# Half-width scheduling of the routed expert matmuls between recurrence steps, with regrouped tiles and a narrower state-space matmul

A Trainium2 kernel in raw Bass, reviewed for correctness before it was run.

## The reference

~~~python
import numpy as np
import jax
import jax.numpy as jnp
def _softmax(x, axis=-1):
    return jax.nn.softmax(x, axis=axis)
def _gelu(x):
    return jax.nn.gelu(x, approximate=True)
def _silu(x):
    return jax.nn.silu(x)
def _sigmoid(x):
    return jax.nn.sigmoid(x)
def _layernorm(x, axis=-1, eps=1e-05):
    m = jnp.mean(x, axis=axis, keepdims=True)
    v = jnp.var(x, axis=axis, keepdims=True)
    return (x - m) / jnp.sqrt(v + eps)
def _scatter_add(tgt, idx, src, axis=0):
    return tgt.at[idx].add(src)
def _segment_sum(src, seg, n):
    return jax.ops.segment_sum(src, seg, n)
kernel_name = 'mk_adaln_d1_jaxref_r8_7c14a1'
def setup_inputs(seed: int=0):
    np.random.seed(seed)
    _w = jnp.asarray
    def _L0_attn_setup():
        import jax, jax.numpy as jnp
        import numpy as np
        DIM, SSM, RNN = (128, 64, 128)
        key = jax.random.key(seed)
        ks = jax.random.split(key, 16)
        s = 0.02
        B, N = (8, 256)
        return {'x': jax.random.normal(ks[0], (B, N, DIM), jnp.float32), 'A': jax.random.normal(ks[1], (SSM, SSM), jnp.float32) * s, 'Bw': jax.random.normal(ks[2], (SSM, DIM), jnp.float32) * s, 'Bb': jnp.zeros((SSM,), jnp.float32), 'Cw': jax.random.normal(ks[3], (DIM, SSM), jnp.float32) * s, 'Cb': jnp.zeros((DIM,), jnp.float32), 'Dw': jax.random.normal(ks[4], (DIM, DIM), jnp.float32) * s, 'Db': jnp.zeros((DIM,), jnp.float32), 'W_ih': jax.random.normal(ks[5], (3 * RNN, DIM), jnp.float32) * s, 'b_ih': jnp.zeros((3 * RNN,), jnp.float32), 'W_hh': jax.random.normal(ks[6], (3 * RNN, RNN), jnp.float32) * s, 'b_hh': jnp.zeros((3 * RNN,), jnp.float32), 'proj_w': jax.random.normal(ks[7], (DIM, RNN), jnp.float32) * s, 'proj_b': jnp.zeros((DIM,), jnp.float32), 'gate_w': jax.random.normal(ks[8], (2, DIM), jnp.float32) * s, 'gate_b': jnp.zeros((2,), jnp.float32)}
    _L0_attn_in = _L0_attn_setup()
    def _L0_ffn_setup():
        import jax, jax.numpy as jnp
        import numpy as np
        B, S, H, E, DFF = (4, 512, 128, 8, 512)
        key = jax.random.key(seed)
        k0, k1, k2, k3 = jax.random.split(key, 4)
        hidden_states = jax.random.normal(k0, (B, S, H), dtype=jnp.float32)
        gate_w = jax.random.normal(k1, (E, H), dtype=jnp.float32) * 0.02
        w1 = jax.random.normal(k2, (E, H, DFF), dtype=jnp.float32) * 0.02
        b1 = jnp.zeros((E, DFF), dtype=jnp.float32)
        w2 = jax.random.normal(k3, (E, DFF, H), dtype=jnp.float32) * 0.02
        b2 = jnp.zeros((E, H), dtype=jnp.float32)
        return {'hidden_states': hidden_states, 'gate_w': gate_w, 'w1': w1, 'b1': b1, 'w2': w2, 'b2': b2}
    _L0_ffn_in = _L0_ffn_setup()
    _L0_c = _w((lambda *s: np.random.randn(*s).astype(np.float32) * 0.05)(8, 128))
    _L0_wmod = _w((lambda *s: np.random.randn(*s).astype(np.float32) * 0.05)(128, 6 * 128) * 128 ** (-0.5))
    _d = {'L0_attn_x': _L0_attn_in['x'], 'L0_attn_A': _L0_attn_in['A'], 'L0_attn_Bw': _L0_attn_in['Bw'], 'L0_attn_Bb': _L0_attn_in['Bb'], 'L0_attn_Cw': _L0_attn_in['Cw'], 'L0_attn_Cb': _L0_attn_in['Cb'], 'L0_attn_Dw': _L0_attn_in['Dw'], 'L0_attn_Db': _L0_attn_in['Db'], 'L0_attn_W_ih': _L0_attn_in['W_ih'], 'L0_attn_b_ih': _L0_attn_in['b_ih'], 'L0_attn_W_hh': _L0_attn_in['W_hh'], 'L0_attn_b_hh': _L0_attn_in['b_hh'], 'L0_attn_proj_w': _L0_attn_in['proj_w'], 'L0_attn_proj_b': _L0_attn_in['proj_b'], 'L0_attn_gate_w': _L0_attn_in['gate_w'], 'L0_attn_gate_b': _L0_attn_in['gate_b'], 'L0_ffn_gate_w': _L0_ffn_in['gate_w'], 'L0_ffn_w1': _L0_ffn_in['w1'], 'L0_ffn_b1': _L0_ffn_in['b1'], 'L0_ffn_w2': _L0_ffn_in['w2'], 'L0_ffn_b2': _L0_ffn_in['b2'], 'L0_c': _L0_c, 'L0_wmod': _L0_wmod}
    _x0 = _d['L0_attn_x']
    _d['L0_attn_x'] = jax.random.normal(jax.random.fold_in(jax.random.key(seed), 1), (8, 512, 128), dtype=_x0.dtype)
    del _x0
    return _d
def reference(L0_attn_x, L0_attn_A, L0_attn_Bw, L0_attn_Bb, L0_attn_Cw, L0_attn_Cb, L0_attn_Dw, L0_attn_Db, L0_attn_W_ih, L0_attn_b_ih, L0_attn_W_hh, L0_attn_b_hh, L0_attn_proj_w, L0_attn_proj_b, L0_attn_gate_w, L0_attn_gate_b, L0_ffn_gate_w, L0_ffn_w1, L0_ffn_b1, L0_ffn_w2, L0_ffn_b2, L0_c, L0_wmod):
    def _L0_attn_ref(x, A, Bw, Bb, Cw, Cb, Dw, Db, W_ih, b_ih, W_hh, b_hh, proj_w, proj_b, gate_w, gate_b):
        import jax, jax.numpy as jnp
        import numpy as np
        DIM, SSM, RNN = (128, 64, 128)
        B, N, D = x.shape
        R = W_hh.shape[1]
        bx = jnp.einsum('bnd,sd->bns', x, Bw) + Bb
        dx = jnp.einsum('bnd,ed->bne', x, Dw) + Db
        gx = jax.nn.sigmoid(jnp.einsum('bnd,gd->bng', x, gate_w) + gate_b)
        ih = jnp.einsum('bnd,rd->bnr', x, W_ih) + b_ih
        bx_t = jnp.swapaxes(bx, 0, 1)
        dx_t = jnp.swapaxes(dx, 0, 1)
        gx_t = jnp.swapaxes(gx, 0, 1)
        ih_t = jnp.swapaxes(ih, 0, 1)
        h_ssm0 = jnp.zeros((B, A.shape[0]), x.dtype)
        h_rnn0 = jnp.zeros((B, R), x.dtype)
        def step(carry, inp):
            h_ssm, h_rnn = carry
            bxt, dxt, gxt, iht = inp
            h_ssm = jax.nn.silu(h_ssm @ A.T + bxt)
            y_ssm = h_ssm @ Cw.T + Cb + dxt
            hh = h_rnn @ W_hh.T + b_hh
            i_r, i_z, i_n = jnp.split(iht, 3, axis=-1)
            h_r, h_z, h_n = jnp.split(hh, 3, axis=-1)
            r = jax.nn.sigmoid(i_r + h_r)
            z = jax.nn.sigmoid(i_z + h_z)
            n = jnp.tanh(i_n + r * h_n)
            h_rnn = (1.0 - z) * n + z * h_rnn
            y_rnn = h_rnn @ proj_w.T + proj_b
            fused = gxt[:, :1] * y_ssm + gxt[:, 1:2] * y_rnn
            return ((h_ssm, h_rnn), fused)
        _, out = jax.lax.scan(step, (h_ssm0, h_rnn0), (bx_t, dx_t, gx_t, ih_t))
        return jnp.swapaxes(out, 0, 1)
    def _L0_ffn_ref(hidden_states, gate_w, w1, b1, w2, b2):
        import jax, jax.numpy as jnp
        import numpy as np
        B, S, H, E, DFF = (4, 512, 128, 8, 512)
        b, s, h = hidden_states.shape
        x = hidden_states.reshape(-1, h)
        gate_logits = x @ gate_w.T
        gate_probs = jax.nn.softmax(gate_logits, axis=-1)
        expert_idx = jnp.argmax(gate_probs, axis=-1)
        expert_w = jnp.take_along_axis(gate_probs, expert_idx[:, None], axis=1)[:, 0]
        out = jnp.zeros_like(x)
        n_experts = w1.shape[0]
        for e in range(n_experts):
            ye = jax.nn.relu(x @ w1[e] + b1[e]) @ w2[e] + b2[e]
            sel = (expert_idx == e)[:, None]
            out = out + jnp.where(sel, ye * expert_w[:, None], 0.0)
        return out.reshape(b, s, h)
    x = L0_attn_x
    mod = (_silu(L0_c) @ L0_wmod).reshape(L0_c.shape[0], 6, 1, -1)
    sa, ca, ga, sb, cb, gb = (mod[:, 0], mod[:, 1], mod[:, 2], mod[:, 3], mod[:, 4], mod[:, 5])
    ga = (2 * (ga >= 0) - 1) * jnp.maximum(jnp.abs(ga), 0.25)
    gb = (2 * (gb >= 0) - 1) * jnp.maximum(jnp.abs(gb), 0.25)
    h = _layernorm(x, axis=-1) * (1 + ca) + sa
    x = x + ga * _L0_attn_ref(h, L0_attn_A, L0_attn_Bw, L0_attn_Bb, L0_attn_Cw, L0_attn_Cb, L0_attn_Dw, L0_attn_Db, L0_attn_W_ih, L0_attn_b_ih, L0_attn_W_hh, L0_attn_b_hh, L0_attn_proj_w, L0_attn_proj_b, L0_attn_gate_w, L0_attn_gate_b)
    h = _layernorm(x, axis=-1) * (1 + cb) + sb
    x = x + gb * _L0_ffn_ref(h, L0_ffn_gate_w, L0_ffn_w1, L0_ffn_b1, L0_ffn_w2, L0_ffn_b2)
    return x
_drawn_inputs = setup_inputs
def setup_inputs(seed=0):
    import zlib
    import numpy as np
    out = dict(_drawn_inputs(seed))
    spreads = {'L0_attn_Bb': (0.0, 0.8),
     'L0_attn_Cb': (0.0, 0.571),
     'L0_attn_Db': (0.0, 0.614),
     'L0_attn_b_ih': (0.0, 0.8),
     'L0_attn_b_hh': (0.0, 0.8),
     'L0_attn_proj_b': (0.0, 0.582),
     'L0_attn_gate_b': (0.0, 0.8),
     'L0_ffn_b1': (0.0, 0.8),
     'L0_ffn_b2': (0.0, 0.8)}
    factors = {'L0_attn_A': 8.0,
     'L0_attn_Bw': 8.0,
     'L0_attn_Cw': 8.0,
     'L0_attn_W_ih': 8.0,
     'L0_attn_W_hh': 8.0,
     'L0_attn_proj_w': 8.0,
     'L0_attn_gate_w': 8.0,
     'L0_ffn_gate_w': 8.0,
     'L0_ffn_w1': 8.0,
     'L0_ffn_w2': 8.0}
    for name, (base, spread) in spreads.items():
        noise = np.random.default_rng([zlib.crc32(name.encode()), seed]).standard_normal(out[name].shape)
        drawn = base * np.exp(spread * noise) if base else spread * noise
        out[name] = jnp.asarray(drawn.astype(out[name].dtype))
    for name, factor in factors.items():
        out[name] = (out[name] * factor).astype(out[name].dtype)
    return out
~~~

## The kernel before

This version passed the check below.

Parts that the change does not touch are left out, as marked.

~~~python
import concourse.bass as bass
from concourse import mybir
from contextlib import ExitStack
F32 = mybir.dt.float32
BF16 = mybir.dt.bfloat16
I32 = mybir.dt.int32
U32 = mybir.dt.uint32
ALU = mybir.AluOpType
ACT = mybir.ActivationFunctionType
AX = mybir.AxisListType
P = 128
B = 8
T = 16
NT = 32
SSM = 64
E = 8
FC = 4
EPS = 1e-5
BANK = 512
COLS = 64
S_WIDE = 128
KB = 3
W_HH, W_IH, W_B, W_DG = 0, 3 * P, 6 * P, 7 * P
W_PROJ = W_DG + P + 2
W_ROUTE = W_PROJ + P
W_MOD = W_ROUTE + E
W_ALL = W_MOD + 6 * P
BI_ALL = 2 * P + 2
CB_N, CB_IH, CB_HH = 0, 2, 5
CB_ALL = 8
C_ID, C_SCORE = 0, P
C_ALL = C_SCORE + E
Y_S, Y_G, Y_R = 0, P, P + 2
SEED_STEPS = 5
WG_R, WG_Z, WG_N, WG_M = 0, P, 2 * P, 3 * P
WG_PARTS = 4
BIAS_STEPS = 9
SIZE = [6, 7, 7, 6, 5]
NG = len(SIZE)
FIRST = [sum(SIZE[:k]) for k in range(NG)]
GMAX = max(SIZE)
SMAX = GMAX + E - 1
SLOT0 = [sum(SIZE[:k]) + k * (E - 1) for k in range(NG + 1)]
NSLOT = SLOT0[NG]
ORDER = [("slot", n) for n in range(SLOT0[NG - 1])]
for i in range(SIZE[-1] + E - 1):
    ORDER.append(("slot", SLOT0[NG - 1] + i))
    if i % 4 == 3 and i // 4 < 2:
        ORDER.append(("expert", i // 4))
ORDER += [("expert", e) for e in range(sum(what == "expert" for what, _ in ORDER), E)]
SLOT_OF = {i: n for i, (what, n) in enumerate(ORDER) if what == "slot"}
EXPERT_OF = {i: n for i, (what, n) in enumerate(ORDER) if what == "expert"}
DISPATCH_STEPS = 10
PLACE_STEPS = 5
ROUTE_STEPS = 6
BLOCKS = -(-(E * GMAX + E - 1) // FC) * FC
NBUF = 7
ND = 4
RING = 12
NO = 4
W_EXP = 2 * FC * P + FC + P
ENDED = (2, 2, 0, 0, 0, 0, 0, 0, 0, 1, 1, 0, 0, 0, 1, 0)
NEXT = (0, 0, 0, 0, 0, 0, 0, 1, 1, 0, 0, 1, 1, 1, 0, 0)
ROOM = 2
PICK = ("ABCXD", "BDCAX")
DVE_COST = (270, 215)
DVE_ROOM = (0, 0, 0, 215, 0, 270, 270, 0, 215, 0, 0, 0, 0, 270, 270, 215)
DVE_EARLY = {2: 15, 4: 15, 9: 23, 10: 23}
ACT_ROOM = (1, 1, 1, 1, 2, 1, 2, 1, 1, 1, 2, 2, 1, 1, 2, 2)
def taken(u):
    return (ENDED[u % T] if u >= T else 0) + (NEXT[u % T] if u < (NT - 1) * T else 0)
def group_of_tile(j):
    return max(k for k in range(NG) if FIRST[k] <= j)
FIXED0 = SLOT0[NG - 1]
EXTRA0 = FIXED0 + E
def fixed_expert(n):
    return n - FIXED0 if FIXED0 <= n < EXTRA0 else None
def turn(n):
    return n if n < FIXED0 else n - E
def slot_of_turn(q):
    return q if q < FIXED0 else q + E
def group_of_slot(n):
    return max(k for k in range(NG) if SLOT0[k] <= n)
def last_tile(k):
    return FIRST[k] + SIZE[k] - 1
NS = FIRST[-1] + SIZE[-1]
def place_at(j, n):
# ... lines 88 to 90 left out
def dispatch_at(k, n):
    at = (last_tile(k) + 2) * T
    return at + (2 + n if at < NT * T else 13 + n // 2)
def scatter_at(j):
    return (j + 2) * T + (4 if j + 2 < NT else 0)
def rows_at(k):
    return dispatch_at(k, DISPATCH_STEPS - 1) + 1
def order_of_units(k):
    first, end = SLOT0[k], SLOT0[k + 1] if k < NG - 1 else len(ORDER)
    todo = [("X", first, 0)]
    for n in range(first, end):
        todo += [("A", n, 0), ("A", n, 1)]
        if n > first:
            todo += [("B", n - 1, 0), ("B", n - 1, 1)]
        if k == NG - 1 and n + 1 in SLOT_OF:
            todo += [("X", n + 1, 0)]
        todo += [("C", n, 0), ("C", n, 1)]
        if k < NG - 1 and n + 1 < end:
            todo += [("X", n + 1, 0)]
        todo += [("D", n, 0), ("D", n, 1)]
    return todo + [("B", end - 1, 0), ("B", end - 1, 1)]
def schedule():
    at, on_act, ready, act_ops, dve_used, relu_open = {}, set(), {}, {}, {}, set()
    def may(event, u, place):
        return event in ready and ready[event] <= (u, place)
    def ok(unit, u, place, first):
        kind, n, h = unit
        new = n == first
        if kind == "X":
            return new or may(("C", n - 1, 0), u, place)
        if kind == "A":
            return may(("X", n, 0), u, place) and (new or (may(("C", n - 1, h), u, place) and ("D", n - 1, h) in ready))
        if kind == "C":
            return may(("A", n, h), u, place) and ("A", n, 1) in ready and (new or ("B", n - 1, h) in ready)
        if kind == "D":
            return may(("A", n, h), u, place) and (new or may(("B", n - 1, 1), u, place))
        return may(("C", n, h), u, place) and ("D", n, 1) in ready
    def dve_room(u):
        return 270 if u // T < DVE_EARLY.get(u % T, 0) else DVE_ROOM[u % T]
    def home(unit, u, place):
        kind, n, h = unit
        if kind == "D" or unit[0::2] == ("B", 0):
            return "PE"
        if (kind == "B" or kind != "X" and h) and dve_used.get(u, 0) + DVE_COST[kind == "B"] <= dve_room(u):
            return "DVE"
        if kind != "B" and act_ops.get(u + (place > 0), 0) < ACT_ROOM[(u + (place > 0)) % T]:
            return "ACT"
        return None
    u = 0
    for k in range(NG - 1):
        first, end = SLOT0[k], SLOT0[k + 1]
        head = {"X": [], "A": [], "B": [], "C": [], "D": []}
        for unit in order_of_units(k):
            head[unit[0]].append(unit)
        u = max(rows_at(k) + 4, u)
        while any(head.values()) and u < NT * T:
            place = 0
            while place < ROOM - taken(u):
                for kind in PICK[place > 0]:
                    unit = head[kind][0] if head[kind] else None
                    where = home(unit, u, place) if unit and ok(unit, u, place, first) else None
                    if where:
                        break
                else:
                    break
                head[kind].pop(0)
                at.setdefault(u, []).append(unit)
                ready[unit] = (u, place + 1)
                if where == "ACT":
                    act_ops[u + (place > 0)] = act_ops.get(u + (place > 0), 0) + 1
                    ready[unit] = (u + (place > 0) + 1, 0)
                    if unit[2]:
                        on_act.add(unit)
                if where == "DVE":
                    dve_used[u] = dve_used.get(u, 0) + DVE_COST[kind == "B"]
                    ready[unit] = (u + 1, 1)
                if kind in "AC" and unit[2]:
                    relu_open.update(range(u, ready[unit][0] + ready[unit][1]))
                place += 1
            u += 1
    def room(u):
        return 3 if u < NT * T + T else 2
    u, used = NT * T, 0
    for k in range(NG):
        if k < NG - 1 and rows_at(k) + 4 > u:
            u, used = rows_at(k) + 4, 0
        for i, what in enumerate(order_of_units(k)):
            if what in ready:
                continue
            if i == 1:
                u, used = u + 1, 0
            while used >= room(u):
                u, used = u + 1, 0
            at.setdefault(u, []).append(what)
            used += 1
            if k < NG - 1 and what[0] in "AC" and what[2]:
                on_act.add(what)
    return at, on_act, relu_open
def pre_steps():
    pre, rstd = {}, {}
    for j in range(1, NT):
        at = (j - 1) * T
        steps = (at + 2, at + 3, at + 4, at + 5) if j < 3 else (at - 7, at - 6, at, at + 1)
        for part, u in enumerate(steps):
            pre.setdefault(u, []).append((j, part))
        rstd.setdefault(steps[1], []).append(j)
    return pre, rstd
PRE_AT, RSTD_AT = pre_steps()
UNITS, ON_ACT, RELU_OPEN = schedule()
Y_STEP = {SLOT_OF[i]: u for u, what in UNITS.items() for kind, i, second in what
          if kind == "B" and second and i in SLOT_OF}
Y_AT = {u: n for n, u in Y_STEP.items()}
def final_steps():
    gather, final, u, f = {}, {}, 0, 0
    for k in range(NG):
        done = Y_STEP[SLOT0[k + 1] - 1]
        for i in range(SIZE[k]):
            u = max(u + 1, done + 4)
            if u < NT * T:
                u += min((14 - u) % T, (5 - u) % T if k >= 2 else T)
            if u >= NT * T:
                u = max(u, gather[FIRST[k] + i - 1] + (9 if k < NG - 1 else 3), NT * T + 13)
            gather[FIRST[k] + i] = u
            f = max(f + 1, u + (4 if u < NT * T else 12), NT * T + 18 if u + 4 >= NT * T else 0)
            final[FIRST[k] + i] = f
    return gather, final
GATHER_AT, FINAL_AT = final_steps()
OUT_AT = {j: u + (0 if u + 2 > NT * T else 2 if u % T == 2 else 1) for j, u in FINAL_AT.items()}
TAIL = NT * T + 1
TAIL_X = TAIL + 1
X_STEP = {SLOT_OF[i]: u for u, what in UNITS.items() for kind, i, second in what if kind == "X"}
U_END = max(max(FINAL_AT.values()), max(UNITS)) + 4
def adaln_kernel(nc, x, silu_in, weights, ssm_weights, w1, b1, w2, b2, col_bias, bias_a, bias_b,
                 bias_const, const, out):
    ctx = ExitStack()
    with ctx:
        def sb(name, shape, dt=F32):
            return ctx.enter_context(nc.sbuf_tensor(name, shape, dt))
        def bank(name):
            return ctx.enter_context(nc.psum_tensor(name, [P, 512], F32))
        def sem(name):
            return ctx.enter_context(nc.semaphore(name))
        x_sb = sb("x_sb", [P, NT * P])
        w_sb = sb("w_sb", [P, W_ALL])
        ws_sb = sb("ws_sb", [P, 2 * P])
        w_all = sb("w_all", [P, E, W_EXP])
        wx = sb("wx", [P, NBUF, W_EXP])
        wx1, wx2 = wx[:, :, 0:FC * P], wx[:, :, FC * P:2 * FC * P]
        bx1, bx2 = wx[:, :, 2 * FC * P:2 * FC * P + FC], wx[:, :, 2 * FC * P + FC:W_EXP]
        cb_sb = sb("cb_sb", [P, CB_ALL])
        gate_bias = sb("gate_bias", [P, 3])
# ... lines 242 to 259 left out
        zeros = sb("zeros", [P, BANK])
        s_ring = sb("s_ring", [P, 2, T, S_WIDE])
        s_hist = sb("s_hist", [P, P])
        r_fac = sb("r_fac", [P, 2, B, 2])
# ... lines 264 to 286 left out
        h2_ring = sb("h2_ring", [P, RING, P])
        h2T = sb("h2T", [P, 2, P])
        lmax = sb("lmax", [P, 1])
        ld = sb("ld", [P, E])
# ... lines 291 to 337 left out
        rows = [nc.dram_tensor(f"rows{g}", (BLOCKS * P, P), F32) for g in range(3)]
# ... lines 339 to 399 left out
        def blocks(k):
            return rows[k % 3].ap().rearrange("(s p) d -> p s d", p=P)
        def rows_bank(n):
            return hid_bank[0][:, P:2 * P] if X_STEP[n] < TAIL_X else rs_bank[0][:, 0:P]
        def bias1(i, chunk):
# ... lines 405 to 409 left out
            return bx1[:, turn(n) % NBUF, chunk:chunk + 1]
        def dense_y(e):
            return (nz_bank[0], nz_bank[1], rs_bank[0], rs_bank[1])[e % ND][:, 0:P]
        mod_sa, mod_ca, mod_ga, mod_sb, mod_cb, mod_gb = (mod[:, k * P:(k + 1) * P] for k in range(6))
# ... lines 414 to 417 left out
        def _(eng):
# ... lines 419 to 440 left out
            def load_expert(n):
# ... lines 442 to 448 left out
                e = eng.value_load(expert[0:1, k, s:s + 1], min_val=0, max_val=E - 1)
                eng.dma_start(wx[:, b:b + 1, :], w_all[:, bass.ds(e, 1), :]).then_inc(wx_loaded[b], 16)
                if s == 0 and k < NG - 1:
                    eng.wait_ge(scattered[k % 3], 16 * sum(SIZE[i] for i in range(k % 3, k + 1, 3)))
                at = block_of[n] = eng.value_load(place[0:1, k, s:s + 1], min_val=0, max_val=BLOCKS - 1)
                if n >= EXTRA0:
                    eng.dma_start(xs_last[:, n - FIXED0:n - FIXED0 + 1, :],
                                  blocks(k)[:, bass.ds(at, 1), :]).then_inc(last_loaded[n - FIXED0], 16)
                    return
                eng.dma_start(xs_sb[:, b:b + 1, :], blocks(k)[:, bass.ds(at, 1), :]).then_inc(xs_loaded[b], 16)
            def load_fixed(n):
                k = NG - 1
                if n == FIXED0:
                    eng.wait_ge(scattered[k % 3], 16 * sum(SIZE[i] for i in range(k % 3, k + 1, 3)))
                at = fixed_expert(n) * GMAX
                eng.dma_start(xs_last[:, n - FIXED0:n - FIXED0 + 1, :],
                              blocks(k)[:, at:at + 1, :]).then_inc(last_loaded[n - FIXED0], 16)
            def store_y(n):
                k, b = group_of_slot(n), n % NBUF
                ge(eng, y_ready, n + 1)
                at = block_of.pop(n) if fixed_expert(n) is None else fixed_expert(n) * GMAX
                eng.dma_start(blocks(k)[:, bass.ds(at, 1), :], y_sb[:, b:b + 1, :]).then_inc(y_stored[b], 16)
            load_at = {}
            for n in range(NSLOT):
# ... lines 473 to 497 left out
        def _(eng):
# ... lines 499 to 509 left out
            eng.wait_ge(zeros_set, 3)
            def rstd(j, mv, ve, rs, step, ve_done, ready):
                ge(eng, step, 3 * j + 2)
                ge(eng, ready, j)
                nc.gpsimd.tensor_tensor(ve[:, :], mv[:, 1:2], eps[:, :], ALU.add).then_inc(ve_done, 1)
                ge(eng, ve_done, j + 1)
                nc.gpsimd.tensor_tensor(rs[:, :], ve[:, :], half[:, :], ALU.pow).then_inc(ready, 1)
            def index(tensor, j):
                return bass.IndirectOffsetOnAxis(ap=tensor[:, j:j + 1], axis=0)
            def scatter(j):
# ... lines 520 to 526 left out
                nc.gpsimd.indirect_dma_start(rows[k % 3].ap(), index(pos, j),
                                             h2_ring[:, j % RING, :], None).then_inc(scattered[k % 3], 16)
            def gather(j):
                k = group_of_tile(j)
# ... lines 531 to 556 left out
        def _(eng):
            eng.dma_start(w_sb[:, W_MOD:], weights[:, W_MOD:]).then_inc(m_loaded, 16)
            eng.wait_ge(zeros_set, 1)
            def clear(ring, first, end, width):
                nc.scalar.copy(ring[:, 1, first:end, :], zeros[:, 0:width].unsqueeze(1).to_broadcast(
                    [P, end - first, width])).then_inc(ring_cleared, 1)
            eng.wait_ge(c_loaded, 16)
            nc.scalar.activation(ct_sig[:, :], ct_sb[:, :], ACT.Silu).then_inc(ct_done, 1)
# ... lines 565 to 588 left out
            def leave_psum(kind, i, second):
                h = kind == "C"
                if kind == "X":
                    n = SLOT_OF[i]
                    ge(eng, x_filled, n + 1)
                    nc.scalar.copy(xT[:, n % 2, :], rows_bank(n)).then_inc(xT_ready, 1)
                elif second:
                    ge(eng, w1b_ready, 2 * i + h + 1)
# ... lines 597 to 602 left out
            def step(g, c, q, t):
# ... lines 604 to 629 left out
                if exists(j):
# ... lines 631 to 634 left out
                    if t == 9:
                        ge(eng, h2T_filled, j + 1)
                        nc.scalar.copy(h2T[:, 1 - q, :], work[:, 0:P]).then_inc(h2T_ready, 1)
                    if t == 12:
                        exponentials(j)
# ... lines 640 to 679 left out
        def _(eng):
# ... lines 681 to 683 left out
            nc.vector.tensor_copy(ct_tok[:, :].rearrange("p (t b) -> p t b", b=B),
                                  ct_sig[:, :].unsqueeze(1).to_broadcast([P, T, B])).then_inc(ct_ready, 1)
            def layer_norm(j, st, mv, rs, xc, scale, shift, out, step, rs_ready, ready, part):
                xs = x_sb[:, j * P:(j + 1) * P]
                if part == 0:
# ... lines 689 to 696 left out
                if part == 3:
                    ge(eng, step, 3 * j + 3)
                    ge(eng, rs_ready, j + 1)
                    nc.vector.scalar_tensor_tensor(out=out, in0=xc[:, :], scalar=rs[:, 0:1], in1=shift,
                                                   op0=ALU.mult, op1=ALU.add).then_inc(ready, 1)
            def pre(j, part):
                if part == 3:
# ... lines 704 to 718 left out
            eng.wait_ge(seed_step, 1)
            nc.vector.tensor_scalar(r_seed[:, :], zeros[:, 0:P], gate_bias[:, 0:1], None, ALU.add).then_inc(seed_step, 1)
            nc.vector.tensor_scalar(s_seed[:, :], zeros[:, 0:P], gate_bias[:, 2:3], None, ALU.add).then_inc(seed_step, 1)
            nc.vector.tensor_scalar(n_seed[:, :], zeros[:, 0:P], cb_sb[:, CB_N:CB_N + 1], 0.5,
                                    ALU.add, ALU.mult).then_inc(seed_step, 1)
# ... lines 724 to 727 left out
            eng.wait_ge(mod_filled, 1)
            nc.vector.tensor_scalar(mod_ca, nz_bank[0][:, P:2 * P], 1.0, None, ALU.add).then_inc(mod_taken, 1)
            nc.vector.tensor_copy(mod_sa, nz_bank[0][:, 0:P]).then_inc(mod_taken, 1)
            eng.wait_ge(mod_taken, 1)
# ... lines 732 to 742 left out
            def modulation(n):
                if n == 0:
                    eng.wait_ge(mod_copied, 1)
                    nc.vector.tensor_scalar(mod_cb, mod_cb, 1.0, None, ALU.add).then_inc(mod_step, 1)
                if n == 1:
                    nc.vector.tensor_scalar(ms, gates, 0.0, 2.0, ALU.is_ge, ALU.mult).then_inc(mod_step, 1)
# ... lines 749 to 751 left out
                if n == 3:
                    eng.wait_ge(mod_step, 3)
                    nc.vector.tensor_scalar(ma, ma, 0.25, None, ALU.max).then_inc(mod_step, 1)
                if n == 4:
                    eng.wait_ge(mod_step, 4)
                    nc.vector.scalar_tensor_tensor(out=gates, in0=ms, scalar=-1.0, in1=ma,
                                                   op0=ALU.add, op1=ALU.mult).then_inc(mod_ready, 1)
            def bias_part(n):
# ... lines 760 to 768 left out
                if what == 1 and k == 0:
                    nc.vector.tensor_scalar(bias_bf[0:KB, :], part_b[:, :], mask, None, ALU.mult).then_inc(bias_step, 1)
                if what == 1 and k > 0:
                    nc.vector.scalar_tensor_tensor(out=bias_bf[0:KB, :], in0=part_b[:, :], scalar=mask,
# ... lines 773 to 808 left out
            def tables(n):
                if n == 0:
                    eng.wait_ge(iota_set, 3)
                    nc.vector.tensor_scalar(before[:, :], order_i[:, :], 0.0, None, ALU.is_gt).then_inc(tables_set, 1)
                if n == 1:
                    nc.vector.tensor_copy(count[:, :], count_i[:, :]).then_inc(tables_set, 1)
# ... lines 815 to 836 left out
            def lay_out(k, n):
# ... lines 838 to 845 left out
                if n == 1:
                    nc.vector.reduce_sum(n_slots[:, :], over[:, :, fixed:m], AX.X).then_inc(dispatch, 1)
                if n == 2:
                    nc.vector.tensor_tensor_scan(end_slot[:, :], ones_e[:, :], n_slots[:, :], 0.0,
# ... lines 850 to 870 left out
            def step(g, c, q, t):
# ... lines 872 to 926 left out
                if c == NT + 1 and t < E:
# ... lines 928 to 930 left out
                    if t == 0:
                        nc.vector.tensor_scalar(acc[:, :], b2_e, gate[:, 0:1], None, ALU.mult).then_inc(acc_step, 1)
                    else:
                        nc.vector.scalar_tensor_tensor(out=acc[:, :], in0=b2_e, scalar=gate[:, t:t + 1],
# ... lines 935 to 951 left out
                for kind, i, second in UNITS.get(g, []):
                    if second and kind in "AC" and (kind, i, second) not in ON_ACT:
                        h = kind == "C"
                        ge(eng, w1b_ready, 2 * i + h + 1)
                        nc.vector.tensor_scalar(hid_b[:, h, :], hid_bank[1][:, 0:P], bias1(i, 2 * h + 1), 0.0,
                                                ALU.add, ALU.max).then_inc(relu_b_ready, 1)
                    if second and kind == "B" and i in EXPERT_OF:
                        e = EXPERT_OF[i]
                        ge(eng, w2_done, 2 * i + 2)
                        ge(eng, acc_step, E + e)
                        nc.vector.scalar_tensor_tensor(out=acc[:, :], in0=dense_y(e), scalar=gate[:, e:e + 1],
                                                       in1=acc[:, :], op0=ALU.mult, op1=ALU.add).then_inc(acc_step, 1)
                    if second and kind == "B" and i in SLOT_OF:
                        n = SLOT_OF[i]
                        ge(eng, w2_done, 2 * i + 2)
                        ge(eng, y_stored[n % NBUF], 16 * (n // NBUF))
                        b2_n = (bx2[:, turn(n) % NBUF, :] if fixed_expert(n) is None
                                else w_all[:, fixed_expert(n), 2 * FC * P + FC:W_EXP])
                        nc.vector.tensor_tensor(y_sb[:, n % NBUF, :], y_bank[:, 0:P], b2_n,
                                                ALU.add).then_inc(y_ready, 1)
                for j in range(NS):
# ... lines 973 to 992 left out
        def _(eng):
            def mm(out, weights, moving, start, stop, skip_group_check=False):
                for c in range(0, weights.shape[1], COLS):
                    last = nc.tensor.matmul(out[c:c + COLS], weights[:, c:c + COLS], moving, start=start, stop=stop,
                                            skip_group_check=skip_group_check)
                return last
            def transpose(out, tile):
                return mm(out, tile, ident, start=True, stop=True)
            def fill(filled):
                mm(filled, zeros[:, 0:P], zeros[:, 0:filled.shape[1]], start=True, stop=True).then_inc(bank_filled, 1)
            eng.wait_ge(zeros_set, 1)
            fill(nz_bank[0][:, 0:3 * P])
# ... lines 1005 to 1009 left out
            for k in range(2):
                mm(nz_bank[k][:, 0:3 * P], ct_tok[:, :], w_sb[:, W_MOD + k * 3 * P:W_MOD + (k + 1) * 3 * P],
                   start=False, stop=True, skip_group_check=True).then_inc(mod_filled, 1)
            def pre(j, q, part):
                if part == 0:
                    ge(eng, h1_ready, j + 1)
                    transpose(work[:, 0:P], h1[:, :]).then_inc(h1T_filled, 1)
                if part == 1:
                    ge(eng, h1T_ready, j + 1)
                    mm(work[:, 0:P], w_sb[:, W_IH + 2 * P:W_IH + 3 * P], h1T[:, q, :],
                       start=True, stop=True).then_inc(in_filled, 1)
                if part == 2:
                    ge(eng, r_seeded, j + 1)
                    ge(eng, s_seeded, j + 1)
                    mm(r_cols(q, 0, P), w_sb[:, W_IH:W_IH + P], h1T[:, q, :],
                       start=False, stop=True, skip_group_check=True)
                if part == 3:
                    if j > 0:
                        ge(eng, n_seeded, 2 * j + 2)
                    mm((work if j else y_bank)[:, 0:P], w_sb[:, W_IH + P:W_IH + 2 * P], h1T[:, q, :],
                       start=True, stop=True).then_inc(iz_filled, 1)
                if part == 4:
                    mm(rs_bank[q][0:SSM, P:2 * P], w_sb[:, W_B:W_B + SSM], h1T[:, q, :],
                       start=False, stop=True, skip_group_check=True)
            eng.wait_ge(s_loaded, 32)
            pre(0, 0, 0)
            eng.wait_ge(w_loaded, 48)
            for part in (1, 3, 2, 4):
                pre(0, 0, part)
            eng.wait_ge(state_zeroed, 6)
            def state_space(g, pq, pt):
                return mm(s_cols(g, S_WIDE), ws_sb[:, 0:SSM], s_ring[:, pq, pt, :],
                          start=False, stop=True, skip_group_check=True)
            def carried(g):
                q, t = g // T % 2, g % T
                if g == 1:
                    eng.wait_ge(wg_scaled, WG_PARTS)
                ge(eng, uw_ready, 2 * g - 1)
                mm(r_cols(q, t), wg[:, WG_M:WG_M + P], mw[:, (g - 1) % 2, :], start=False, stop=True, skip_group_check=True)
            def count_of(kinds, u, place):
                return sum(kind in kinds and second
                           for at, what in UNITS.items() if at <= u
                           for i, (kind, n, second) in enumerate(what) if at < u or i < place)
            def hold_clock(u, place, width):
                ge(eng, relu_b_ready, count_of("AC", u, place))
                mm(hid_bank[1][:, 0:width], ident, w_sb[:, W_MOD:W_MOD + width], start=True, stop=True)
            def unit(kind, i, second):
                h = kind in "CB"
                at = (2 * h + second) * P
                dense = i in EXPERT_OF
                e, n = EXPERT_OF.get(i), SLOT_OF.get(i)
                fixed = None if dense else fixed_expert(n)
                b = None if dense or fixed is not None else turn(n) % NBUF
                whole = dense or fixed is not None
                e = e if dense else fixed
                if kind == "X":
                    if n < FIXED0:
                        eng.wait_ge(xs_loaded[b], 16 * (n // NBUF + 1))
                    else:
                        eng.wait_ge(last_loaded[n - FIXED0], 16)
                    if X_STEP[n] < TAIL_X:
                        ge(eng, relu_a_ready, 2 * i)
                    else:
                        ge(eng, h_ready, NT * T)
                    transpose(rows_bank(n), xs_sb[:, b, :] if n < FIXED0 else xs_last[:, n - FIXED0, :]).then_inc(x_filled, 1)
                    return
                if kind in "AC":
                    if kind == "A" and not second:
                        if dense:
                            ge(eng, h2T_ready, NT)
                        else:
                            if b is not None:
                                eng.wait_ge(wx_loaded[b], 16 * (turn(n) // NBUF + 1))
                            ge(eng, xT_ready, n + 1)
                    ge(eng, (relu_a_ready, relu_b_ready)[second], 2 * i + h)
                    mm(hid_bank[second][:, 0:P], w_all[:, e, at:at + P] if whole else wx1[:, b, at:at + P],
                       h2T[:, (NT - 1) % 2, :] if dense else xT[:, n % 2, :],
                       start=True, stop=True).then_inc((w1a_ready, w1b_ready)[second], 1)
                    return
                if kind == "D" and not second:
                    if not dense:
                        ge(eng, y_ready, n)
                    elif e == 0:
                        ge(eng, hs_ready, NT * T)
                        ge(eng, h_ready, NT * T)
                    elif e >= ND:
                        ge(eng, acc_step, E + e - ND + 1)
                ge(eng, (relu_a_ready, relu_b_ready)[second], 2 * i + h + 1)
                last = mm(dense_y(e) if dense else y_bank[:, 0:P], (hid_a, hid_b)[second][:, h, :],
                          w_all[:, e, FC * P + at:FC * P + at + P] if whole else wx2[:, b, at:at + P],
                          start=kind == "D" and not second, stop=kind == "B" and second > 0)
                if second:
                    last.then_inc(w2_done, 1)
            def repeated(columns):
                return columns.unsqueeze(1).to_broadcast([P, P // E, E])
            def tile_work(c, q, t, g):
                j = c - 1
                if exists(j):
                    jq = 1 - q
                    if t == 0:
                        ge(eng, ld_ready, j)
                        ge(eng, placed, PLACE_STEPS * (j - 1) + 2)
                        mm(work[:, 0:2 * P + 2], ones_tok, bias_bf[:, :],
                           start=True, stop=False)
                        mm(work[:, 0:P + 2], h1T[:, jq, :], w_sb[:, W_DG:W_DG + P + 2], start=False, stop=False)
                    if t == 1:
                        ge(eng, h_ready, c * T)
                        mm(work[:, Y_R:Y_R + P], h_ring[:, jq, :, :].rearrange("p t b -> p (t b)"), w_sb[:, W_PROJ:W_PROJ + P],
                           start=False, stop=False)
                        ge(eng, s_hist_ready, c)
                        mm(work[:, Y_S:Y_S + P], s_hist[:, :], ws_sb[:, P:2 * P],
                           start=False, stop=True).then_inc(y_filled, 1)
                    if t == 9:
                        ge(eng, h2_ready, j + 1)
# ... lines 1124 to 1126 left out
                    if t == 10:
                        ge(eng, h2T_ready, j + 1)
                        mm(work[:, 0:P], h2T[:, jq, :], repeated(w_sb[:, W_ROUTE:W_ROUTE + E]),
                           start=True, stop=True).then_inc(logits_filled, 1)
                    if t == 14:
                        ge(eng, onehot_ready, c)
                        if exists(c + 1):
                            ge(eng, z_seeded, c + 2)
                        if c == 1:
                            eng.wait_ge(tables_set, 4)
                        mm(work[:, 0:P], before[:, :], repeated(onehot[:, j, :]),
                           start=True, stop=True, skip_group_check=True)
                        mm(work[:, P:2 * P], ones_bf[:, :], repeated(onehot[:, j, :]),
                           start=False, stop=True, skip_group_check=True).then_inc(rank_filled, 1)
                if exists(c + 1):
                    if t == 7:
# ... lines 1143 to 1153 left out
            def step(g, c, q, t):
# ... lines 1155 to 1159 left out
                if exists(c):
                    k = (t - 1) % 2
                    ge(eng, uw_ready, 2 * g)
                    mm(r_cols(q, t), wg[:, WG_R:WG_R + P] if g else w_sb[:, W_HH:W_HH + P], u[:, k, :],
                       start=False, stop=True, skip_group_check=True).then_inc(r_ready, 1)
                    ge(eng, h_ready, g)
                    if g == 0:
                        ge(eng, n_seeded, 2)
                    if t == 14 and exists(c + 1):
                        ge(eng, z_seeded, c + 2)
                    mm(n_pairs(q, t), wg[:, WG_N:WG_N + P] if g else w_sb[:, W_HH + 2 * P:W_HH + 3 * P],
                       h_ring[:, pq, pt, :].unsqueeze(2).to_broadcast([P, B, 2]),
                       start=False, stop=True, skip_group_check=True).then_inc(rn_ready, 1)
                    if g == 0:
                        ge(eng, z_seeded, 1)
                    if t == 2 and exists(c + 1):
                        ge(eng, n_seeded, 2 * c + 3)
                    if t == 9 and exists(c + 1):
                        ge(eng, n_seeded, 2 * c + 4)
                    mm(z_cols(q, t), wg[:, WG_Z:WG_Z + P] if g else w_sb[:, W_HH + P:W_HH + 2 * P], h_ring[:, pq, pt, :],
                       start=False, stop=True, skip_group_check=True).then_inc(z_ready, 1)
                if t != 9:
                    tile_work(c, q, t, g)
                units = UNITS.get(g, [])
                for kind, n, second in units:
                    unit(kind, n, second)
                if t == 9:
                    tile_work(c, q, t, g)
                if exists(c):
                    room = 0 if g in RELU_OPEN else ROOM - taken(g) - len(units)
                    if room == 2:
                        hold_clock(g, len(units), 2 * P)
                    if room == 1:
                        hold_clock(g, len(units), P)
                    if g == 0:
                        ge(eng, rn_ready, 2)
                    ge(eng, hs_ready, g)
                    state_space(g, pq, pt).then_inc(s_ready, 1)
                    if exists((g + 1) // T):
                        carried(g + 1)
            steps(step)
def kernel(**inputs):
    import numpy as np
    import concourse.bacc as bacc
    from concourse.bass_utils import run_bass_kernel_spmd
    a = {k.removeprefix("L0_"): np.asarray(v) for k, v in inputs.items()}
    f32 = np.float32
    def zeros(*shape):
        return np.zeros(shape, f32)
    x = a["attn_x"].reshape(B, NT, T, P).transpose(2, 0, 1, 3).reshape(P, NT * P)
    bw = zeros(P, P)
    bw[:, 0:SSM] = a["attn_Bw"].T
    weights = np.concatenate([a["attn_W_hh"].T, a["attn_W_ih"].T, bw, a["attn_Dw"].T, a["attn_gate_w"].T,
                              a["attn_proj_w"].T, a["ffn_gate_w"].T, a["wmod"]], axis=1)
    ssm_weights = np.concatenate([a["attn_A"].T, a["attn_Cw"].T], axis=1)
    w1 = a["ffn_w1"].transpose(1, 0, 2).reshape(P, E * FC * P)
    w2 = a["ffn_w2"].reshape(E, FC, P, P).transpose(2, 0, 1, 3).reshape(P, E * FC * P)
    b1 = a["ffn_b1"].reshape(E * FC, P).T
    bb = zeros(P)
    bb[0:SSM] = a["attn_Bb"]
    b_ih, b_hh = a["attn_b_ih"].reshape(3, P), a["attn_b_hh"].reshape(3, P)
    col_bias = np.stack([b_hh[2], b_ih[2], b_ih[0], b_ih[1], bb, b_hh[0], b_hh[1], zeros(P)], axis=1)
    def rows(*parts):
        return np.tile(np.concatenate(parts), (KB, 1))
# ... lines 1224 to 1229 left out
    arrays = dict(x=x, silu_in=a["c"].T, weights=weights, ssm_weights=ssm_weights, w1=w1, b1=b1, w2=w2, b2=np.tile(a["ffn_b2"].reshape(-1), (P, 1)),
# ... lines 1231 to 1233 left out
    for name, array in arrays.items():
        array = np.ascontiguousarray(array)
        feeds[f"in_{name}"] = array
        args.append(nc.dram_tensor(f"in_{name}", array.shape, mybir.dt.from_np(array.dtype),
                                   kind="ExternalInput").ap())
    args.append(nc.dram_tensor("out_0", (P, NT * P), F32, kind="ExternalOutput").ap())
# ... lines 1240 to 1244 left out
~~~

## The change

The change fills the tensor engine's spare time in each recurrence step more finely. The budget becomes five 64-column halves per step instead of two whole units, so a unit may issue columns 0:64 at the end of one step and 64:128 at the start of the next. The padded state-space matmul shrinks from 128 to 64 columns to free that time. The 31 routed tiles are regrouped as [4, 5, 5, 6, 5, 6], so more expert work finishes under the recurrence and less is left for the tail.

~~~diff
--- before.py
+++ after.py
@@ -17,9 +17,10 @@
 FC = 4
 EPS = 1e-5
 BANK = 512
 COLS = 64
-S_WIDE = 128
+S_WIDE = 64
+HALF = 64
 KB = 3
 W_HH, W_IH, W_B, W_DG = 0, 3 * P, 6 * P, 7 * P
 W_PROJ = W_DG + P + 2
 W_ROUTE = W_PROJ + P
@@ -34,9 +35,9 @@
 SEED_STEPS = 5
 WG_R, WG_Z, WG_N, WG_M = 0, P, 2 * P, 3 * P
 WG_PARTS = 4
 BIAS_STEPS = 9
-SIZE = [6, 7, 7, 6, 5]
+SIZE = [4, 5, 5, 6, 5, 6]
 NG = len(SIZE)
 FIRST = [sum(SIZE[:k]) for k in range(NG)]
 GMAX = max(SIZE)
 SMAX = GMAX + E - 1
@@ -60,9 +61,9 @@
 NO = 4
 W_EXP = 2 * FC * P + FC + P
 ENDED = (2, 2, 0, 0, 0, 0, 0, 0, 0, 1, 1, 0, 0, 0, 1, 0)
 NEXT = (0, 0, 0, 0, 0, 0, 0, 1, 1, 0, 0, 1, 1, 1, 0, 0)
-ROOM = 2
+HALVES = 5
 PICK = ("ABCXD", "BDCAX")
 DVE_COST = (270, 215)
 DVE_ROOM = (0, 0, 0, 215, 0, 270, 270, 0, 215, 0, 0, 0, 0, 270, 270, 215)
 DVE_EARLY = {2: 15, 4: 15, 9: 23, 10: 23}
@@ -109,9 +110,9 @@
             todo += [("X", n + 1, 0)]
         todo += [("D", n, 0), ("D", n, 1)]
     return todo + [("B", end - 1, 0), ("B", end - 1, 1)]
 def schedule():
-    at, on_act, ready, act_ops, dve_used, relu_open = {}, set(), {}, {}, {}, set()
+    at, on_act, ready, act_ops, dve_used, relu_open, begun = {}, set(), {}, {}, {}, set(), {}
     def may(event, u, place):
         return event in ready and ready[event] <= (u, place)
     def ok(unit, u, place, first):
         kind, n, h = unit
@@ -143,31 +144,38 @@
         for unit in order_of_units(k):
             head[unit[0]].append(unit)
         u = max(rows_at(k) + 4, u)
         while any(head.values()) and u < NT * T:
-            place = 0
-            while place < ROOM - taken(u):
+            place = len(at.get(u, []))
+            used = place
+            while used < HALVES - 2 * taken(u):
+                whole = used + 2 <= HALVES - 2 * taken(u)
+                done, spot = (u, place) if whole else (u + 1, 0)
                 for kind in PICK[place > 0]:
                     unit = head[kind][0] if head[kind] else None
-                    where = home(unit, u, place) if unit and ok(unit, u, place, first) else None
-                    if where:
+                    where = home(unit, done, spot) if unit and ok(unit, u, place, first) else None
+                    if where and (whole or unit[0::2] != ("D", 0)):
                         break
                 else:
                     break
+                if done == NT * T or done in at and not whole:
+                    break
                 head[kind].pop(0)
-                at.setdefault(u, []).append(unit)
-                ready[unit] = (u, place + 1)
+                at.setdefault(done, []).append(unit)
+                if not whole:
+                    begun[u] = unit
+                ready[unit] = (done, spot + 1)
                 if where == "ACT":
-                    act_ops[u + (place > 0)] = act_ops.get(u + (place > 0), 0) + 1
-                    ready[unit] = (u + (place > 0) + 1, 0)
+                    act_ops[done + (spot > 0)] = act_ops.get(done + (spot > 0), 0) + 1
+                    ready[unit] = (done + (spot > 0) + 1, 0)
                     if unit[2]:
                         on_act.add(unit)
                 if where == "DVE":
-                    dve_used[u] = dve_used.get(u, 0) + DVE_COST[kind == "B"]
-                    ready[unit] = (u + 1, 1)
+                    dve_used[done] = dve_used.get(done, 0) + DVE_COST[kind == "B"]
+                    ready[unit] = (done + 1, 1)
                 if kind in "AC" and unit[2]:
                     relu_open.update(range(u, ready[unit][0] + ready[unit][1]))
-                place += 1
+                place, used = place + 1, used + (2 if whole else 1)
             u += 1
     def room(u):
         return 3 if u < NT * T + T else 2
     u, used = NT * T, 0
@@ -184,9 +192,9 @@
             at.setdefault(u, []).append(what)
             used += 1
             if k < NG - 1 and what[0] in "AC" and what[2]:
                 on_act.add(what)
-    return at, on_act, relu_open
+    return at, on_act, relu_open, begun
 def pre_steps():
     pre, rstd = {}, {}
     for j in range(1, NT):
         at = (j - 1) * T
@@ -195,9 +203,9 @@
             pre.setdefault(u, []).append((j, part))
         rstd.setdefault(steps[1], []).append(j)
     return pre, rstd
 PRE_AT, RSTD_AT = pre_steps()
-UNITS, ON_ACT, RELU_OPEN = schedule()
+UNITS, ON_ACT, RELU_OPEN, BEGUN = schedule()
 Y_STEP = {SLOT_OF[i]: u for u, what in UNITS.items() for kind, i, second in what
           if kind == "B" and second and i in SLOT_OF}
 Y_AT = {u: n for n, u in Y_STEP.items()}
 def final_steps():
@@ -1052,40 +1060,31 @@
                            for i, (kind, n, second) in enumerate(what) if at < u or i < place)
             def hold_clock(u, place, width):
                 ge(eng, relu_b_ready, count_of("AC", u, place))
                 mm(hid_bank[1][:, 0:width], ident, w_sb[:, W_MOD:W_MOD + width], start=True, stop=True)
-            def unit(kind, i, second):
+            def wait_for(kind, i, second):
                 h = kind in "CB"
-                at = (2 * h + second) * P
                 dense = i in EXPERT_OF
                 e, n = EXPERT_OF.get(i), SLOT_OF.get(i)
-                fixed = None if dense else fixed_expert(n)
-                b = None if dense or fixed is not None else turn(n) % NBUF
-                whole = dense or fixed is not None
-                e = e if dense else fixed
                 if kind == "X":
                     if n < FIXED0:
-                        eng.wait_ge(xs_loaded[b], 16 * (n // NBUF + 1))
+                        eng.wait_ge(xs_loaded[turn(n) % NBUF], 16 * (n // NBUF + 1))
                     else:
                         eng.wait_ge(last_loaded[n - FIXED0], 16)
                     if X_STEP[n] < TAIL_X:
                         ge(eng, relu_a_ready, 2 * i)
                     else:
                         ge(eng, h_ready, NT * T)
-                    transpose(rows_bank(n), xs_sb[:, b, :] if n < FIXED0 else xs_last[:, n - FIXED0, :]).then_inc(x_filled, 1)
                     return
+                if kind == "A" and not second:
+                    if dense:
+                        ge(eng, h2T_ready, NT)
+                    else:
+                        if fixed_expert(n) is None:
+                            eng.wait_ge(wx_loaded[turn(n) % NBUF], 16 * (turn(n) // NBUF + 1))
+                        ge(eng, xT_ready, n + 1)
                 if kind in "AC":
-                    if kind == "A" and not second:
-                        if dense:
-                            ge(eng, h2T_ready, NT)
-                        else:
-                            if b is not None:
-                                eng.wait_ge(wx_loaded[b], 16 * (turn(n) // NBUF + 1))
-                            ge(eng, xT_ready, n + 1)
                     ge(eng, (relu_a_ready, relu_b_ready)[second], 2 * i + h)
-                    mm(hid_bank[second][:, 0:P], w_all[:, e, at:at + P] if whole else wx1[:, b, at:at + P],
-                       h2T[:, (NT - 1) % 2, :] if dense else xT[:, n % 2, :],
-                       start=True, stop=True).then_inc((w1a_ready, w1b_ready)[second], 1)
                     return
                 if kind == "D" and not second:
                     if not dense:
                         ge(eng, y_ready, n)
@@ -1094,13 +1093,35 @@
                         ge(eng, h_ready, NT * T)
                     elif e >= ND:
                         ge(eng, acc_step, E + e - ND + 1)
                 ge(eng, (relu_a_ready, relu_b_ready)[second], 2 * i + h + 1)
-                last = mm(dense_y(e) if dense else y_bank[:, 0:P], (hid_a, hid_b)[second][:, h, :],
-                          w_all[:, e, FC * P + at:FC * P + at + P] if whole else wx2[:, b, at:at + P],
-                          start=kind == "D" and not second, stop=kind == "B" and second > 0)
-                if second:
-                    last.then_inc(w2_done, 1)
+            def unit(kind, i, second, first=0, end=P):
+                h = kind in "CB"
+                at = (2 * h + second) * P
+                dense = i in EXPERT_OF
+                e, n = EXPERT_OF.get(i), SLOT_OF.get(i)
+                fixed = None if dense else fixed_expert(n)
+                b = None if dense or fixed is not None else turn(n) % NBUF
+                whole = dense or fixed is not None
+                e = e if dense else fixed
+                span = slice(first, end)
+                if first == 0:
+                    wait_for(kind, i, second)
+                if kind == "X":
+                    source = xs_sb[:, b, :] if n < FIXED0 else xs_last[:, n - FIXED0, :]
+                    last = mm(rows_bank(n)[:, span], source, ident[:, span], start=True, stop=True)
+                    filled = x_filled
+                elif kind in "AC":
+                    last = mm(hid_bank[second][:, span], w_all[:, e, at:at + P] if whole else wx1[:, b, at:at + P],
+                              (h2T[:, (NT - 1) % 2, :] if dense else xT[:, n % 2, :])[:, span], start=True, stop=True)
+                    filled = (w1a_ready, w1b_ready)[second]
+                else:
+                    last = mm((dense_y(e) if dense else y_bank[:, 0:P])[:, span], (hid_a, hid_b)[second][:, h, :],
+                              w_all[:, e, FC * P + at + first:FC * P + at + end] if whole else wx2[:, b, at + first:at + end],
+                              start=kind == "D" and not second, stop=kind == "B" and second > 0 and end == P)
+                    filled = w2_done if second else None
+                if end == P and filled is not None:
+                    last.then_inc(filled, 1)
             def repeated(columns):
                 return columns.unsqueeze(1).to_broadcast([P, P // E, E])
             def tile_work(c, q, t, g):
                 j = c - 1
@@ -1180,18 +1201,18 @@
                        start=False, stop=True, skip_group_check=True).then_inc(z_ready, 1)
                 if t != 9:
                     tile_work(c, q, t, g)
                 units = UNITS.get(g, [])
-                for kind, n, second in units:
-                    unit(kind, n, second)
+                for i, (kind, n, second) in enumerate(units):
+                    unit(kind, n, second, HALF if i == 0 and g - 1 in BEGUN else 0, P)
+                if g in BEGUN:
+                    unit(*BEGUN[g], 0, HALF)
                 if t == 9:
                     tile_work(c, q, t, g)
                 if exists(c):
-                    room = 0 if g in RELU_OPEN else ROOM - taken(g) - len(units)
-                    if room == 2:
-                        hold_clock(g, len(units), 2 * P)
-                    if room == 1:
-                        hold_clock(g, len(units), P)
+                    room = HALVES - 2 * taken(g) - 2 * len(units) + (g - 1 in BEGUN) - (g in BEGUN)
+                    if room > 0 and g not in RELU_OPEN:
+                        hold_clock(g, len(units), room * HALF)
                     if g == 0:
                         ge(eng, rn_ready, 2)
                     ge(eng, hs_ready, g)
                     state_space(g, pq, pt).then_inc(s_ready, 1)
~~~

## The check

The check is the build for the chip, then a run in the instruction-level simulator with its race detector on. The run must end, and the outputs must be finite and agree with the reference within bounds. The ways it can end:

A. it passes
B. a data race: two accesses to the same memory (SBUF, PSUM or DRAM) that nothing orders, a PSUM bank conflict among them
C. a semaphore race: a wait that different increments can meet, or an increment or clear that is not ordered with a wait and can change what the wait sees
D. deadlock or hang: instructions wait on each other for ever, whether the build finds the cycle, the simulator stops, or the run times out
E. NaN or inf turns up in an output or on the way
F. wrong values: finite, but they differ from the reference by more than the check allows
G. a read of memory that was never written or still holds another tile's data, or an access out of bounds
H. the build refuses the kernel: no space, an operand or instruction that the hardware rules do not allow, or a check of the builder such as low-precision accumulation
I. the chip stops the program with an error

## The review, before the run

**Split units.** `wait_for` runs only with the first half, and the semaphore increment comes only with `end == P`. Each unit therefore still waits once and increments at most once.

- A, C and X use `start=True` on each half. The second start clears written-bits, not data, and nothing accumulates there afterwards. Safe.
- D/0 opens the `y_bank` sum and must not be split. `unit[0::2] != ("D", 0)` excludes it. D/1 and B accumulate with `start=False`. Safe.
- A begun unit is entry 0 of the next step, because `done in at and not whole` breaks otherwise. This agrees with `HALF if i == 0 and g - 1 in BEGUN`.
- `done == NT * T` keeps a half from crossing into the tail.

**`hold_clock`.** Room is 0 in a step that begins a half, and `RELU_OPEN` covers the span from the first half. The maximum width is 5*64 = 320, inside one bank and inside the 768 `W_MOD` columns. Safe.

**Sizes.**
- SLOT0 is [0, 11, 23, 35, 48, 60, 73], GMAX is 6 and BLOCKS is 56.
- The last group has 8 fixed and 5 extra slots.
- `rows[k % 3]` now also serves groups 2 and 5, and the scatter counts are parametric.
- `s_ring` shrinks by 8 KiB per partition, more than any growth elsewhere.

**The tail, least trusted.** The last group's order puts X(n+1) before C(n): `if k == NG - 1 and n + 1 in SLOT_OF`. That is legal only if X does not wait for C(n). `wait_for` waits on `h_ready` only when `X_STEP[n] >= TAIL_X` (514). Below that it issues `ge(eng, relu_a_ready, 2 * i)`. The count 2*i includes the relu of C(i-1, 0).

In the old version group 3 started at step 448 with 117 units. Capacity was about 20 units per 16 steps, so dozens spilled past 512 and pushed the last group's X units well beyond 514.

Now the spill has to be counted again. The half budgets per step are 1,1,5,5,5,5,5,3,3,3,3,3,3,3,3,5. That is 56 halves, or 28 units, per 16 steps.

- Group 3 has last tile 19 and starts at 352 with 13 slots. Following `ok`, `home`, `ACT_ROOM` and `DVE_ROOM`, its last B/1 lands near step 430.
- Group 4 has last tile 24, `rows_at` 428, and starts at 432 with 12 slots and 108 units. Tracing gives X(first) begun at 432, the second slot's A/0 at 439 and the third's at 445. The eleventh slot's A/0 comes at 493 and the final B/1 at about 504.

Group 4 therefore ends before 512 and leaves nothing over. The tail loop then places:
- 512: X60.
- 513 (from `if i == 1`, room 3): A60/0, A60/1, X61.
- 514: C60/0 and onward.

X_STEP[61] is 513, less than 514. X61 therefore takes the `hid_bank[0]` path and waits for `relu_a_ready >= 122`. Slots before 60 give 120 and A60/0 gives 121. The 122nd increment is the relu of C60/0, which the tensor engine issues only after X61. The queue is in order, so it waits for ever. One or two leftover units would not help, since X60 would still fit in step 512. At least three would be needed, and the trace has about seven steps of margin.

X60 at 512 is a second worry. It now blocks the tensor engine until tile 30's scatter and reload finish, right beside tile 31's remaining work. That could only add another stall.

**Numerics and uninitialised reads.** The narrower state-space matmul drops only padding columns. The halves write all 128 columns before any increment. No concern.

Chances: A 5%, B 4%, C 2%, D 82%, E 1%, F 2%, G 2%, H 2%, I 0%.

Forecast: D.

## The result

The version deadlocked.

~~~text
DeadlockException: Deadlock detected!
simulate(): machine quiescent with 45 timeline(s) still parked — deadlock:
  core 0 I-15106: parked on SemWait { wait: SyncWait { sync_type: semaphore, id: 219, ant_name: Some("w1b_ready"), wait_mode: sem_ge_imm, wait_value: Some(122), wait_reg: None }, receive_overhead_ns: 7 }
  core 0 I-15108: parked on DeviceAcquire { device: Engine { engine: DVE, component: WAIT_STAGE }, role: OTHER, parts: DeviceParts { mask: 65535, mode: 0 } }
  core 0 I-15110: parked on DeviceAcquire { device: Engine { engine: DVE, component: WAIT_STAGE }, role: OTHER, parts: DeviceParts { mask: 65535, mode: 0 } }
  core 0 I-15112: parked on DeviceAcquire { device: Engine { engine: DVE, component: WAIT_STAGE }, role: OTHER, parts: DeviceParts { mask: 65535, mode: 0 } }
  core 0 I-15114: parked on DeviceAcquire { device: Engine { engine: DVE, component: WAIT_STAGE }, role: OTHER, parts: DeviceParts { mask: 65535, mode: 0 } }
  core 0 I-2163: parked on SemWait { wait: SyncWait { sync_type: semaphore, id: 225, ant_name: Some("y_ready"), wait_mode: sem_ge_imm, wait_value: Some(61), wait_reg: None }, receive_overhead_ns: 0 }
  core 0 I-26083: parked on DeviceAcquire { device: Engine { engine: PE, component: WAIT_STAGE }, role: OTHER, parts: DeviceParts { mask: 65535, mode: 0 } }
  core 0 I-26083: parked on SemWait { wait: SyncWait { sync_type: semaphore, id: 220, ant_name: Some("relu_a_ready"), wait_mode: sem_ge_imm, wait_value: Some(122), wait_reg: None }, receive_overhead_ns: 29 }
  core 0 I-26084: parked on DeviceAcquire { device: Engine { engine: PE, component: WAIT_STAGE }, role: OTHER, parts: DeviceParts { mask: 65535, mode: 0 } }
  core 0 I-26086: parked on DeviceAcquire { device: Engine { engine: PE, component: WAIT_STAGE }, role: OTHER, parts: DeviceParts { mask: 65535, mode: 0 } }
  core 0 I-26087: parked on DeviceAcquire { device: Engine { engine: PE, component: WAIT_STAGE }, role: OTHER, parts: DeviceParts { mask: 65535, mode: 0 } }
  core 0 I-26089: parked on DeviceAcquire { device: Engine { engine: PE, component: WAIT_STAGE }, role: OTHER, parts: DeviceParts { mask: 65535, mode: 0 } }
  core 0 I-26090: parked on DeviceAcquire { device: Engine { engine: PE, component: WAIT_STAGE }, role: OTHER, parts: DeviceParts { mask: 65535, mode: 0 } }
  core 0 I-26092: parked on DeviceAcquire { device: Engine { engine: PE, component: WAIT_STAGE }, role: OTHER, parts: DeviceParts { mask: 65535, mode: 0 } }
[cut]
~~~

## The repair

A later version passed the same check. Against the failing version:

~~~diff
--- before.py
+++ after.py
@@ -30,19 +30,19 @@
 CB_N, CB_IH, CB_HH = 0, 2, 5
 CB_ALL = 8
 C_ID, C_SCORE = 0, P
 C_ALL = C_SCORE + E
 Y_S, Y_G, Y_R = 0, P, P + 2
 SEED_STEPS = 5
 WG_R, WG_Z, WG_N, WG_M = 0, P, 2 * P, 3 * P
 WG_PARTS = 4
 BIAS_STEPS = 9
-SIZE = [4, 5, 5, 6, 5, 6]
+SIZE = [5, 7, 8, 6, 5]
 NG = len(SIZE)
 FIRST = [sum(SIZE[:k]) for k in range(NG)]
 GMAX = max(SIZE)
 SMAX = GMAX + E - 1
 SLOT0 = [sum(SIZE[:k]) + k * (E - 1) for k in range(NG + 1)]
 NSLOT = SLOT0[NG]
 ORDER = [("slot", n) for n in range(SLOT0[NG - 1])]
 for i in range(SIZE[-1] + E - 1):
     ORDER.append(("slot", SLOT0[NG - 1] + i))
~~~

## Why

**The fault.** Two rules about the last group's X units disagree. `order_of_units` puts X(n+1) before C(n) when `k == NG - 1 and n + 1 in SLOT_OF`. `wait_for` picks the wait by step number: with `X_STEP[n] < TAIL_X` it issues `ge(eng, relu_a_ready, 2 * i)`, and the count 2*i includes the relu of C(i-1, 0). An X of the last group, after its first, that lands before step 514 therefore waits for work behind it in its own queue.

**How the change reaches it.** Both rules were already in the passing version. What moved is the step number.

- Before: the last group but one, with 13 slots and 117 units, could not begin before step 448. `ROOM - taken(u)` allows at most 20 + 20 + 20 + 25 = 85 units from there to step 512. At least 32 went to the tail loop ahead of the last group.
- After: it can begin at 432 with 12 slots, 108 units. The half budgets from there sum to 4*56 + 66 = 290 halves, 145 units. It can finish before 512.

With at most two units left over, the tail loop puts X60 at step 512. It moves to 513 at `if i == 1`, then places A60/0, A60/1 and X61 there, because `room(u)` is 3. C60/0 goes to 514. So `X_STEP[61]` is 513, below `TAIL_X` = 514.

**The tool's message.** The tensor engine is parked on `relu_a_ready` 122. Three units could ask for that value: X61 (2*61), A61/0 (2*61 + 0) and B60/0 (2*60 + 1 + 1). The wait on `w1b_ready` 122 is the relu of C60/1 (2*60 + 1 + 1). The relu of A60/1 waits for 121 and comes earlier in the Vector code, so A60/1 had been issued and C60/1 had not.

In tensor-engine code order between those two stand only the units X61 and C60/0, and C60/0 asks for 121. The waiter is X61. Slots 0 to 59 give 120 increments and A60/0 gives the 121st. The 122nd is the relu of C60/0, which the tensor engine issues after X61. The cycle closes there. The wait on `y_ready` 61 fits `store_y(60)`, which follows from the same stop.

**The repair.** It changes only `SIZE`, to `[5, 7, 8, 6, 5]`. The last group but one is again tiles 20 to 25, can begin at 448 at the earliest and has 117 units. The half budgets before 512 sum to 3*56 + 66 = 234 halves, 117 units with nothing wasted. Some are wasted: if it begins there, at step 450 only A/0 and A/1 of the first slot can go, which leaves one half idle. The exact spill is not counted here.

The pass settles what matters. The last group now starts at slot 54, and the order and the guard are unchanged. Had X55 been placed before 514, it would have waited for 110 with only 109 possible. So `X_STEP[55]` is at least 514.

This moves the schedule off the fault and leaves the fault in the code. Another grouping or budget that empties the backlog would meet it again. The halves, `BEGUN`, `HALVES` and `S_WIDE = 64` all stay in the passing version, so splitting units is not wrong in itself; the larger budget only helps the backlog vanish.

A check such as `X_STEP[FIXED0 + 1] >= TAIL_X` at build time would expose the next case (not run). Lowering the wait to 121 would not be enough: C60/0 would then write `hid_bank[0]` with nothing ordering it after the ScalarE copy of X61 out of the same bank (not run).

**Not settled.** The step at which group 4 ended, and how many units (none, one or two) were left over.

## On a chip

It would hang a chip too: matmuls keep program order and X61's semaphore value can only come from work queued behind it, so the execute would time out. This rests on the code, on the Trainium skill's "TensorE: Matmul & The Clock Gate" for the order of matmuls, and on its "Debugging Trainium Hangs", which lists an unsatisfiable set of semaphore waits as a cause of kernel hangs.

## The review in hindsight

The review named the semaphore and the value that the tool then reported, and the instruction that the message, read with the code, points to. The deciding step was to replay the tail loop with an empty backlog: "A60/0, A60/1, X61" in step 513, so "X_STEP[61] is 513, less than 514". From there it counted 120 + 1 against 122. It also computed how far the trace could be off ("At least three would be needed"), which made the forecast robust to small errors.

Two small flaws do not affect the result. The budget of "56 halves" per 16 steps was taken for every period, but `taken` drops `NEXT` from step `(NT - 1) * T` = 496 on, so the last period has 66; this only strengthens the argument. It also had the old group 3 start at step 448, although the old group 2 had 126 units from step 352 on and only 6*20 = 120 fit before 448; the old spill was larger still. The "second worry" about X60 at step 512 was no error, but it was not the stop: the Vector engine had passed the wait for A60/1, which follows X60 in the queue.

## What to carry to other kernels

When an instruction order is chosen by one property (here the group) and its wait by another (here the step number), check every combination the schedule can produce, most of all after a change that makes the schedule faster. An in-order queue deadlocks when a wait needs an increment that can come only through work standing later in the same queue, even if another engine makes the increment. Recount the wait value for the first few units after each boundary with real numbers, and do not take a retuned size that passes as proof that the two rules now agree.
